# A change to a kernel

A Trainium2 kernel in raw Bass. Each change is traced through the code before it is run; then its result is given, and at the end why.

## The inputs

From the reference program:

~~~python
kernel_name = 'mk_xattn_seq_d2_seqx_r4_44d6f7'
~~~

The reference program's inputs, by name, type and shape:

~~~text
x: float32 [2, 512, 320]
ctx_768: float32 [2, 1024, 192]
L0_xattn_Wq: float32 [320, 320]
L0_xattn_Wk: float32 [192, 320]
L0_xattn_Wv: float32 [192, 320]
L0_xattn_Wq_ca: float32 [4, 320]
L0_xattn_Wk_ca: float32 [192, 320]
L0_xattn_Wv_ca: float32 [192, 320]
L0_xattn_Wout: float32 [320, 320]
L0_xattn_b_out: float32 [320]
L1_xattn_n1_g: float32 [320]
L1_xattn_n1_b: float32 [320]
L1_xattn_q1: float32 [320, 320]
L1_xattn_k1: float32 [320, 320]
L1_xattn_v1: float32 [320, 320]
L1_xattn_o1_w: float32 [320, 320]
L1_xattn_o1_b: float32 [320]
L1_xattn_n2_g: float32 [320]
L1_xattn_n2_b: float32 [320]
L1_xattn_q2: float32 [320, 320]
L1_xattn_k2: float32 [192, 320]
L1_xattn_v2: float32 [192, 320]
L1_xattn_o2_w: float32 [320, 320]
L1_xattn_o2_b: float32 [320]
L1_xattn_n3_g: float32 [320]
L1_xattn_n3_b: float32 [320]
L1_xattn_ff_w1: float32 [320, 2560]
L1_xattn_ff_b1: float32 [2560]
L1_xattn_ff_w2: float32 [1280, 320]
L1_xattn_ff_b2: float32 [320]
~~~

## The kernel

This version passes the check below.

~~~python
import numpy as np
import concourse.bass as bass
from concourse import mybir
F32 = mybir.dt.float32
F32R = mybir.dt.float32r
ALU = mybir.AluOpType
ACT = mybir.ActivationFunctionType
AX = mybir.AxisListType
B, SQ, D = 2, 512, 320
SK, DC = 1024, 192
TOK = B * SQ
TT = TOK // 128
FTILES = [(0, 128), (128, 128), (256, 64)]
KF = len(FTILES)
CT, CP = 2, 96
NCA = 4
UQ = DC
H0, D0 = 8, 40
H1, D1 = 20, 16
FF = 4 * D
FT = FF // 128
EPS = 1e-5
RING = 4
PRING = 4
SBANKS = (4, 5, 6)
OBANK = 7
class Attention:
    def __init__(self, name, heads, d, width, terms_q, terms_k, nq, qt, keys, lead):
        self.name, self.heads, self.d = name, heads, d
        self.width = width
        self.g = 128 // width
        self.pairs = self.g // 2
        self.groups = B * heads // self.g
        self.terms_q, self.terms_k = terms_q, terms_k
        self.rows = d * len(terms_q)
        self.nq, self.qt, self.nqt = nq, qt, nq // qt
        self.keys = keys
        self.kt = -(-keys // 128)
        self.size = [min(128, keys - 128 * t) for t in range(self.kt)]
        self.chunks = [(c, min(512, keys - c)) for c in range(0, keys, 512)]
        self.items = [(j, q, c) for j in range(self.g) for q in range(self.nqt) for c in range(len(self.chunks))]
        self.per_step = len(self.items) // self.kt
        self.lead = lead
        self.cols = self.g * self.nqt
        self.scale = float(d) ** -0.5
        self.loops = (self.groups - 2) // 3
        assert self.kt < lead < 2 * self.kt + 1 and len(self.items) % self.kt == 0
HH_L = (0, 0, 1)
H_LH = (0, 1, 0)
HHLL = (0, 0, 1, 1)
HLHL = (0, 1, 0, 1)
A_MAIN = Attention("main", H0, D0, 64, HH_L, H_LH, SQ, 128, SK - NCA, 11)
A_CA = Attention("ca", H0, D0, 64, HH_L, H_LH, UQ, 96, SQ, 6)
A_SELF = Attention("self", H1, D1, 32, HHLL, HLHL, SQ, 128, SQ, 6)
A_CROSS = Attention("cross", H1, D1, 32, HHLL, HLHL, SQ, 128, SK, 11)
class At:
    def __init__(self, loop, off):
        self.loop, self.off = loop, off
        self.slot = off % 3
    def plus(self, k):
        return At(self.loop, self.off + k)
    def times(self, per, k=0):
        return self.loop * (3 * per) + (self.off * per + k)
    def turn(self, per, k=0):
        return self.loop * per + ((self.off // 3 + 1) * per + k)
def build(nc, ins, out_dram):
    at = [16512]
    def place(name, shape, dt=F32, offset=None):
        size = int(np.prod(shape[1:])) * 4
        if offset is None:
            offset = at[0]
            at[0] += -(-size // 32) * 32
        return nc.alloc_sbuf_tensor_at(name, shape, dt, offset=offset)
    def region(size):
        start = at[0]
        at[0] += size
        return start
    ident = place("ident", [128, 128])
    params = place("params", [128, 38])
    brows = place("brows", [128, 4, D])
    onehot = place("onehot", [CP, 2, SQ])
    hmask = place("hmask", [128, KF, H0 * NCA])
    w_s0 = place("w_s0", [128, KF, D])
    w_s1 = place("w_s1", [128, KF, D])
    w_s2 = place("w_s2", [128, KF, D])
    w_pad_a = place("w_pad_a", [128, 5, D])
    w_pad_b = place("w_pad_b", [128, 5, D])
    act_t = place("act_t", [128, KF, TOK])
    resid = place("resid", [128, TT, D])
    r1 = region(max(16384 + 4 * 2560 + 2 * 2560, 20480 + 6144))
    ctx_t = place("ctx_t", [CP, CT, B * SK], offset=r1)
    w_k0 = place("w_k0", [CP, CT, D], offset=r1 + 16384)
    w_v0 = place("w_v0", [CP, CT, D], offset=r1 + 18944)
    w_k2 = place("w_k2", [CP, CT, D], offset=r1 + 21504)
    w_v2 = place("w_v2", [CP, CT, D], offset=r1 + 24064)
    w_kca = place("w_kca", [CP, CT, D], offset=r1 + 26624)
    w_vca = place("w_vca", [CP, CT, D], offset=r1 + 29184)
    out_t = place("out_t", [128, 10, SQ], offset=r1)
    ca_t = place("ca_t", [128, 8, UQ], offset=r1 + 20480)
    r2 = region(3 * 8192 + 3 * 16384 + 3 * 4096 + PRING * 4096)
    q_st = [place(f"q_st{s}", [128, 2048], F32R, offset=r2 + 8192 * s) for s in range(3)]
    k_st = [place(f"k_st{s}", [128, 4096], F32R, offset=r2 + 24576 + 16384 * s) for s in range(3)]
    v_st = [place(f"v_st{s}", [128, 8, 128], F32, offset=r2 + 73728 + 4096 * s) for s in range(3)]
    probs = place("probs", [128, PRING, 2, SQ], F32, offset=r2 + 86016)
    w_ff1 = place("w_ff1", [128, KF, 2 * FF], F32, offset=r2)
    w_ff2 = place("w_ff2", [128, FT, D], F32, offset=r2 + 30720)
    ff_t = place("ff_t", [128, FT, TOK], F32, offset=r2 + 43520)
    gelu = place("gelu", [128, 2, SQ], F32, offset=r2 + 84480)
    split = place("split", [128, RING, 2, SQ], F32R, offset=r2 + 86016)
    r4 = region(4096)
    vpad0 = place("vpad0", [128, 2, H0, 64], offset=r4)
    ep3 = place("ep3", [32, B, SQ], offset=r4)
    vpad1 = place("vpad1", [128, 2, H1, 32])
    maxp = place("maxp", [128, 3, 32])
    negm = place("negm", [128, 3, 16])
    msplit = place("msplit", [16, 3, 2, 128], F32R)
    r5 = region(2048)
    turned = place("turned", [128, SQ], offset=r5)
    back = place("back", [128, SQ])
    recip = place("recip", [128, 32])
    ca_nat = place("ca_nat", [NCA, B, DC], offset=r5)
    r6 = region(2560)
    xhat = place("xhat", [128, 2, D], offset=r6)
    wqca = place("wqca", [NCA, D], offset=r6)
    q2t = place("q2t", [128, KF, UQ], offset=r6)
    stats = place("stats", [128, 6])
    mv = place("mv", [128, TT, 2])
    rstd = place("rstd", [128, TT])
    std = place("std", [128, TT])
    eps = place("eps", [128, 1])
    kbd = place("kbd", [128, B, KF, H0, NCA])
    vbd = place("vbd", [128, B, KF, H0, NCA])
    vw = place("vw", [32, B, D], offset=r1 + 26624)
    p3 = place("p3", [CP, B, 2, 32], offset=r1 + 29184)
    s3 = place("s3", [CP, 2, 32], offset=r1 + 29696)
    assert at[0] <= 229344, at[0]
    PS = nc.alloc_psum_tensor("PS", [128, 8, 512], F32)
    def dram(name, shape):
        return nc.dram_tensor(name, shape, F32, kind="Internal").ap()
    q0_d, x0_d = dram("q0_d", [2, B * D, SQ]), dram("x0_d", [2, B * D, SQ])
    k0_d, cq_d = dram("k0_d", [2, B * D, SK]), dram("cq_d", [2, B * D, UQ])
    q1_d, k1_d = dram("q1_d", [2, B * D, SQ]), dram("k1_d", [2, B * D, SQ])
    q2_d, k2_d = dram("q2_d", [2, B * D, SQ]), dram("k2_d", [2, B * D, SK])
    v0_d, vx_d = dram("v0_d", [8, 128, 8, 128]), dram("vx_d", [8, 128, 4, 128])
    v1_d, v2_d = dram("v1_d", [10, 128, 4, 128]), dram("v2_d", [10, 128, 8, 128])
    count = [0]
    def sem(name):
        count[0] += 1
        return nc.alloc_semaphore(name)
    loads = {
        "a": [(act_t, "x_t"), (w_s0, "Wq"), (ctx_t, "ctx_t"), (w_k0, "Wk"), (w_v0, "Wv")],
        "b": [(resid, "x"), (w_k2, "k2"), (w_v2, "v2"), (w_kca, "Wk_ca"), (w_vca, "Wv_ca"), (w_s1, "Wout"),
              (wqca, "Wq_ca"), (ca_nat, "ca"), (hmask, "hmask"), (ident, "ident"), (onehot, "onehot"),
              (params, "params"), (w_pad_a, "Wout_g"), (w_pad_b, "Wq_g"), (w_s2, "v1")],
    }
    loaded_a, loaded_b = sem("loaded_a"), sem("loaded_b")
    ALL_A, ALL_B = 16 * len(loads["a"]), 16 * (len(loads["b"]) + 1)
    def rows_of(dst, b, m, c, n):
        f0, fn = FTILES[m]
        return dst[:, b * D + f0:b * D + f0 + fn, c:c + n].rearrange("t f n -> f t n")
    def feat_job(w, parts, ktiles, src, m, b, c, n, dst):
        f0, fn = FTILES[m]
        return dict(kind="s", mm=[(w[0:p, k, f0:f0 + fn], src(k, p)) for k, p in zip(range(ktiles), parts)],
                    m=fn, n=n, src=None, dst=rows_of(dst, b, m, c, n))
    XP = [128, 128, 64]
    CPS = [CP, CP]
    def x_cols(b):
        return lambda k, p: act_t[0:p, k, b * SQ:(b + 1) * SQ]
    def c_cols(b, c):
        return lambda k, p: ctx_t[0:p, k, b * SK + c:b * SK + c + 512]
    def v_job(mm, layer, dst, b, t):
        return dict(kind="v", mm=mm, layer=layer, src=None,
                    dst=dst[b * (4 if layer == 0 else 5):(b + 1) * (4 if layer == 0 else 5), :, t, :]
                    .rearrange("g p c -> p g c"))
    def first_jobs():
        jobs = []
        for b in range(B):
            jobs += [feat_job(w_s0, XP, KF, x_cols(b), m, b, 0, SQ, q0_d) for m in range(KF)]
            jobs += [dict(kind="s", mm=None, m=FTILES[m][1], n=SQ, src=x_cols(b)(m, FTILES[m][1]),
                          dst=rows_of(x0_d, b, m, 0, SQ)) for m in range(KF)]
            for c in (0, 512):
                jobs += [feat_job(w_k0, CPS, CT, c_cols(b, c), m, b, c, 512, k0_d) for m in range(KF)]
            jobs += [dict(kind="s", mm=[(wqca[:, FTILES[m][0]:FTILES[m][0] + FTILES[m][1]], ca_nat[:, b, :])],
                          m=FTILES[m][1], n=UQ, src=None, dst=rows_of(cq_d, b, m, 0, UQ)) for m in range(KF)]
            for t in range(8):
                jobs.append(v_job([(ctx_t[0:CP, k, b * SK + t * 128:b * SK + t * 128 + 128], w_v0[0:CP, k, :])
                                   for k in range(CT)], 0, v0_d, b, t))
            for t in range(4):
                j = v_job(None, 0, vx_d, b, t)
                j["src"] = resid[:, b * 4 + t, :]
                jobs.append(j)
        for b in range(B):
            for c in (0, 512):
                jobs += [feat_job(w_k2, CPS, CT, c_cols(b, c), m, b, c, 512, k2_d) for m in range(KF)]
            for t in range(8):
                jobs.append(v_job([(ctx_t[0:CP, k, b * SK + t * 128:b * SK + t * 128 + 128], w_v2[0:CP, k, :])
                                   for k in range(CT)], 1, v2_d, b, t))
        return jobs
    def self_jobs():
        jobs = []
        for b in range(B):
            for m in range(KF):
                jobs.append(feat_job(w_s0, XP, KF, x_cols(b), m, b, 0, SQ, q1_d))
                jobs.append(feat_job(w_s1, XP, KF, x_cols(b), m, b, 0, SQ, k1_d))
            for t in range(4):
                jobs.append(v_job([(act_t[0:p, k, (b * 4 + t) * 128:(b * 4 + t + 1) * 128], w_s2[0:p, k, :])
                                   for k, p in enumerate(XP)], 1, v1_d, b, t))
        return jobs
    def cross_jobs():
        return [feat_job(w_s0, XP, KF, x_cols(b), m, b, 0, SQ, q2_d) for b in range(B) for m in range(KF)]
    class Projection:
        def __init__(self, name, jobs):
            self.jobs, ns, nv, nm = [], 0, 0, 0
            for j in jobs:
                if j["kind"] == "s":
                    j["i"], ns = ns, ns + 1
                    if j["mm"]:
                        nm += 1
                        j["mm_count"] = nm
                else:
                    j["i"], nv = nv, nv + 1
                    if j["mm"]:
                        nm += 1
                        j["mm_count"] = nm
                self.jobs.append(j)
            self.ns, self.nv = ns, nv
            self.product = sem(name + "_product")
            self.high = sem(name + "_high")
            self.low = sem(name + "_low")
            self.padded = sem(name + "_padded")
            self.stored = [sem(f"{name}_stored{s}") for s in range(RING)]
            self.vstored = [sem(f"{name}_vstored{s}") for s in range(2)]
        def wait_stored(self, eng):
            for s in range(RING):
                n = len(range(s, self.ns, RING))
                if n:
                    eng.wait_ge(self.stored[s], 16 * n)
            for s in range(2):
                n = len(range(s, self.nv, 2))
                if n:
                    eng.wait_ge(self.vstored[s], 16 * n)
    first = Projection("first", first_jobs())
    selfp = Projection("selfp", self_jobs())
    crossp = Projection("crossp", cross_jobs())
    def split_bank(j):
        return PS[0:j["m"], j["i"] % RING, 0:j["n"]]
    def value_bank(j):
        return PS[:, 4 + j["i"] % 2, 0:D]
    def pe_projection(pe, ph):
        for j in ph.jobs:
            if not j["mm"]:
                continue
            if j["kind"] == "s":
                if j["i"] >= RING:
                    pe.wait_ge(ph.low, j["i"] - RING + 1)
                o = split_bank(j)
            else:
                if j["i"] >= 2:
                    pe.wait_ge(ph.padded, j["i"] - 2 + 1)
                o = value_bank(j)
            for k, (w, a) in enumerate(j["mm"]):
                mm = nc.tensor.matmul(o, w, a, start=(k == 0), stop=(k == len(j["mm"]) - 1))
            mm.then_inc(ph.product, 1)
    def act_projection(act, ph):
        for j in ph.jobs:
            if j["mm"]:
                act.wait_ge(ph.product, j["mm_count"])
            i = j["i"]
            if j["kind"] == "s":
                if i >= RING:
                    act.wait_ge(ph.stored[i % RING], 16 * (i // RING))
                nc.scalar.copy(split[0:j["m"], i % RING, 0, 0:j["n"]],
                               split_bank(j) if j["mm"] else j["src"]).then_inc(ph.high, 1)
            else:
                if i >= 2:
                    act.wait_ge(ph.vstored[i % 2], 16 * (i // 2))
                s = value_bank(j) if j["mm"] else j["src"]
                if j["layer"] == 0:
                    v = s.rearrange("p (h d) -> p h d", d=D0)
                    nc.scalar.copy(vpad0[:, i % 2, :, 0:31], v[:, :, 0:31])
                    nc.scalar.copy(vpad0[:, i % 2, :, 32:41], v[:, :, 31:40]).then_inc(ph.padded, 1)
                else:
                    nc.scalar.copy(vpad1[:, i % 2, :, 0:D1],
                                   s.rearrange("p (h d) -> p h d", d=D1)).then_inc(ph.padded, 1)
    def dve_projection(dve, ph):
        for j in ph.jobs:
            if j["kind"] == "s":
                i = j["i"]
                dve.wait_ge(ph.high, i + 1)
                nc.vector.tensor_tensor(split[0:j["m"], i % RING, 1, 0:j["n"]],
                                        split_bank(j) if j["mm"] else j["src"],
                                        split[0:j["m"], i % RING, 0, 0:j["n"]].bitcast(F32),
                                        ALU.subtract).then_inc(ph.low, 1)
    def sp_projection(sp, ph):
        for j in ph.jobs:
            i = j["i"]
            if j["kind"] == "s":
                sp.wait_ge(ph.low, i + 1)
                sp.dma_start(j["dst"], split[0:j["m"], i % RING, :, 0:j["n"]].bitcast(F32)).then_inc(
                    ph.stored[i % RING], 16)
            else:
                sp.wait_ge(ph.padded, i + 1)
                pad = vpad0 if j["layer"] == 0 else vpad1
                sp.dma_start(j["dst"], pad[:, i % 2, :, :].rearrange("p h w -> p (h w)").rearrange(
                    "p (g c) -> p g c", c=128)).then_inc(ph.vstored[i % 2], 16)
    for a, (qd, kd, vd, dest) in ((A_MAIN, (q0_d, k0_d, v0_d, out_t)), (A_CA, (cq_d, x0_d, vx_d, ca_t)),
                                  (A_SELF, (q1_d, k1_d, v1_d, out_t)), (A_CROSS, (q2_d, k2_d, v2_d, out_t))):
        a.qd, a.kd, a.vd, a.dest = qd, kd, vd, dest
        n = a.name
        a.qk_loaded = [sem(f"{n}_qk_loaded{s}") for s in range(3)]
        a.v_loaded = [sem(f"{n}_v_loaded{s}") for s in range(3)]
        a.m_loaded = [sem(f"{n}_m_loaded{s}") for s in range(3)]
        a.ones = sem(f"{n}_ones")
        a.score = sem(f"{n}_score")
        a.score_free = sem(f"{n}_score_free")
        a.neg_ready = sem(f"{n}_neg_ready")
        a.m_high = sem(f"{n}_m_high")
        a.pair = sem(f"{n}_pair")
        a.exp = sem(f"{n}_exp")
        a.used = sem(f"{n}_used")
        a.out_read = sem(f"{n}_out_read")
        a.norm = sem(f"{n}_norm")
        a.out_back = sem(f"{n}_out_back")
        a.out_done = sem(f"{n}_out_done")
    def q_view(a, s):
        return q_st[s][:, 0:a.g * a.nq].rearrange("p (j n) -> p j n", j=a.g)
    def k_view(a, s):
        kw = SK if a.keys > SQ else SQ
        return k_st[s][:, 0:a.g * kw].rearrange("p (j n) -> p j n", j=a.g)
    def item_index(a, g, i):
        if isinstance(g.loop, int) and g.loop * 3 + g.off == 0:
            return i, i % 3
        k = i - 1 + (1 if i >= a.per_step else 0)
        per = len(a.items) + 1
        return g.times(per, k), (g.off * per + k) % 3
    def flip_index(a, g):
        per = len(a.items) + 1
        last = isinstance(g.loop, int) and g.loop * 3 + g.off == a.groups - 1
        k = per - 1 + (0 if last else a.per_step)
        return g.times(per, k), (g.off * per + k) % 3
    def max_step(a, g, t):
        n = g.loop * 3 + g.off if isinstance(g.loop, int) else None
        ended = g.plus(-1) if t == 0 and n != 0 and (n is None or n <= a.groups) else None
        if n is not None and n >= a.groups:
            return (ended if n == a.groups else None), []
        return ended, [(i, a.items[i]) for i in range(t * a.per_step, (t + 1) * a.per_step)]
    def ahead(a, g, t):
        return g.plus((t + a.lead) // a.kt), (t + a.lead) % a.kt
    def run_groups(eng, a, body):
        with eng.Fori(0, a.loops) as r:
            for u in range(3):
                body(At(r, u))
        for n in range(3 * a.loops, a.groups):
            body(At(n // 3, n % 3))
    def sp_attention(sp, a, before):
        before.wait_stored(sp)
        sp.wait_ge(a.ones, 1)
        kw = SK if a.keys > SQ else SQ
        rows = a.g * a.d
        def load_qk(g):
            r0 = g.times(rows)
            s = g.slot
            for t, part in enumerate(a.terms_q):
                sp.dma_start(q_view(a, s)[t * a.d:(t + 1) * a.d, :, :].bitcast(F32),
                             a.qd[part, bass.ds(r0, rows), 0:a.nq].rearrange("(j d) n -> d j n", j=a.g)).then_inc(
                    a.qk_loaded[s], 16)
            for t, part in enumerate(a.terms_k):
                sp.dma_start(k_view(a, s)[t * a.d:(t + 1) * a.d, :, :].bitcast(F32),
                             a.kd[part, bass.ds(r0, rows), 0:kw].rearrange("(j d) n -> d j n", j=a.g)).then_inc(
                    a.qk_loaded[s], 16)
        def load_v(g):
            n = g.times(1)
            sp.dma_start(v_st[g.slot][:, 0:a.kt, :],
                         a.vd[bass.ds(n, 1), :, 0:a.kt, :].rearrange("o p t c -> (o p) t c")).then_inc(
                a.v_loaded[g.slot], 16)
        def load_m(g):
            sp.wait_ge(a.score_free, 3 + flip_index(a, g)[0] + 1)
            for part in range(2):
                sp.dma_start(q_st[g.slot][a.rows + part:a.rows + part + 1, 0:a.g * a.nq].bitcast(F32).rearrange(
                    "o (c n) -> o c n", n=a.qt), msplit[0:a.cols, g.slot, part, 0:a.qt].bitcast(F32)).then_inc(
                    a.m_loaded[g.slot], 16)
        for n in range(3):
            load_qk(At(n // 3, n % 3))
            load_v(At(n // 3, n % 3))
        load_m(At(0, 0))
        def body(g):
            load_m(g.plus(1))
            sp.wait_ge(a.pair, g.times(a.kt * a.pairs, a.kt * a.pairs))
            load_qk(g.plus(3))
            sp.wait_ge(a.used, g.times(a.kt * a.pairs, PRING + a.kt * a.pairs))
            load_v(g.plus(3))
        loops = (a.groups - 3) // 3
        with sp.Fori(0, loops) as r:
            for u in range(3):
                body(At(r, u))
        for n in range(3 * loops, a.groups - 1):
            if n + 3 < a.groups:
                body(At(n // 3, n % 3))
            else:
                load_m(At((n + 1) // 3, (n + 1) % 3))
    def pe_attention(pe, a):
        steps = a.kt * a.pairs
        pe.sem_inc(a.used, PRING)
        def maxima(g, t):
            ended, items = max_step(a, g, t)
            for i, (j, q, c) in items:
                k, bank = item_index(a, g, i)
                if i == 0:
                    pe.wait_ge(a.qk_loaded[g.slot], g.turn(16 * 2 * len(a.terms_q)))
                pe.wait_ge(a.score_free, k + 1)
                c0, cn = a.chunks[c]
                nc.tensor.matmul(PS[0:a.qt, SBANKS[bank], 0:cn],
                                 q_view(a, g.slot)[0:a.rows, j, q * a.qt:(q + 1) * a.qt],
                                 k_view(a, g.slot)[0:a.rows, j, c0:c0 + cn],
                                 start=True, stop=True).then_inc(a.score, 1)
            if ended is not None:
                k, bank = flip_index(a, ended)
                pe.wait_ge(a.neg_ready, ended.times(1, 1))
                pe.wait_ge(a.score_free, k + 1)
                nc.tensor.transpose(PS[0:a.cols, SBANKS[bank], 0:a.qt],
                                    negm[0:a.qt, ended.slot, 0:a.cols],
                                    ident[0:a.qt, 0:a.qt]).then_inc(a.score, 1)
        def scores(g, t):
            sz = a.size[t]
            if t == 0:
                pe.wait_ge(a.m_loaded[g.slot], g.turn(32))
            for p in range(a.pairs):
                q = g.times(steps, t * a.pairs + p)
                bank = 2 * ((g.off * steps + t * a.pairs + p) % 2)
                pe.wait_ge(a.exp, q + 1)
                for half in range(2):
                    j = 2 * p + half
                    mm = nc.tensor.matmul(PS[0:sz, bank + half, 0:a.nq],
                                          k_view(a, g.slot)[0:a.rows + 2, j, t * 128:t * 128 + sz],
                                          q_view(a, g.slot)[0:a.rows + 2, j, :], start=True, stop=True)
                mm.then_inc(a.pair, 1)
        def values(g, t):
            sz, w = a.size[t], a.width
            if t == 0:
                pe.wait_ge(a.v_loaded[g.slot], g.turn(16))
                pe.wait_ge(a.out_read, g.times(1, 1))
            for p in range(a.pairs):
                q = g.times(steps, t * a.pairs + p)
                slot = (g.off * steps + t * a.pairs + p) % PRING
                pe.wait_ge(a.exp, q + 3)
                for half in range(2):
                    j = 2 * p + half
                    mm = nc.tensor.matmul(PS[w * j:w * j + w, OBANK, 0:a.nq],
                                          v_st[g.slot][0:sz, t, w * j:w * j + w],
                                          probs[0:sz, slot, half, 0:a.nq],
                                          start=(t == 0), stop=(t == a.kt - 1), tile_position=(0, w * j))
                mm.then_inc(a.used, 1)
        for x in range(a.lead):
            maxima(At(x // a.kt // 3, x // a.kt % 3), x % a.kt)
        scores(At(0, 0), 0)
        def body(g):
            last = isinstance(g.loop, int) and g.loop * 3 + g.off == a.groups - 1
            for t in range(a.kt):
                if t + 1 < a.kt:
                    scores(g, t + 1)
                elif not last:
                    scores(g.plus(1), 0)
                maxima(*ahead(a, g, t))
                values(g, t)
        run_groups(pe, a, body)
    def act_attention(act, a):
        act.sem_inc(a.exp, 2)
        def body(g):
            steps = a.kt * a.pairs
            for t in range(a.kt):
                for p in range(a.pairs):
                    x = g.off * steps + t * a.pairs + p
                    q = g.times(steps, t * a.pairs + p)
                    act.wait_ge(a.pair, q + 1)
                    act.wait_ge(a.used, q + 1)
                    nc.scalar.activation(probs[0:a.size[t], x % PRING, :, 0:a.nq],
                                         PS[0:a.size[t], 2 * (x % 2):2 * (x % 2) + 2, 0:a.nq],
                                         ACT.Exp, scale=a.scale).then_inc(a.exp, 1)
        run_groups(act, a, body)
    def dve_attention(dve, a):
        steps = a.kt * a.pairs
        nch = len(a.chunks)
        dve.sem_inc(a.score_free, 3)
        dve.sem_inc(a.out_read, 1)
        dve.sem_inc(a.out_back, 1)
        def maxima(g, t):
            ended, items = max_step(a, g, t)
            if ended is not None:
                k = item_index(a, ended, len(a.items) - 1)[0]
                dve.wait_ge(a.score_free, 3 + k + 1)
                nc.vector.tensor_reduce(negm[0:a.qt, ended.slot, 0:a.cols],
                                        maxp[0:a.qt, ended.slot, 0:a.cols * nch].rearrange("p (c k) -> p c k", k=nch),
                                        AX.X, ALU.max, negate=True).then_inc(a.neg_ready, 1)
            for i, (j, q, c) in items:
                k, bank = item_index(a, g, i)
                dve.wait_ge(a.score, k + 1)
                nc.vector.tensor_reduce(maxp[0:a.qt, g.slot, i:i + 1], PS[0:a.qt, SBANKS[bank], 0:a.chunks[c][1]],
                                        AX.X, ALU.max).then_inc(a.score_free, 1)
            if ended is not None:
                k, bank = flip_index(a, ended)
                dve.wait_ge(a.score, k + 1)
                src = PS[0:a.cols, SBANKS[bank], 0:a.qt]
                nc.vector.tensor_copy(msplit[0:a.cols, ended.slot, 0, 0:a.qt], src).then_inc(a.m_high, 1)
                dve.wait_ge(a.m_high, ended.times(1, 1))
                nc.vector.tensor_tensor(msplit[0:a.cols, ended.slot, 1, 0:a.qt], src,
                                        msplit[0:a.cols, ended.slot, 0, 0:a.qt].bitcast(F32),
                                        ALU.subtract).then_inc(a.score_free, 1)
        for x in range(a.lead):
            maxima(At(x // a.kt // 3, x // a.kt % 3), x % a.kt)
        def body(g):
            for t in range(a.kt):
                maxima(*ahead(a, g, t))
            dve.wait_ge(a.used, g.times(steps, PRING + steps))
            dve.wait_ge(a.out_back, g.times(1, 1))
            nc.vector.transpose(turned[:, 0:a.nq], PS[:, OBANK, 0:a.nq]).then_inc(a.out_read, 1)
            dve.wait_ge(a.out_read, g.times(1, 2))
            view = turned[:, 0:a.nq].rearrange("p (b r) -> p b r", r=32)
            nc.vector.reciprocal(recip[:, 0:a.nq // 32], view[:, :, 31]).then_inc(a.norm, 1)
            dve.wait_ge(a.norm, g.times(2, 1))
            nc.vector.tensor_tensor(view, view, recip[:, 0:a.nq // 32].rearrange("p (b o) -> p b o", o=1)
                                    .to_broadcast([128, a.nq // 32, 32]), ALU.mult).then_inc(a.norm, 1)
            dve.wait_ge(a.norm, g.times(2, 2))
            dve.wait_ge(a.out_done, g.times(1, 1))
            nc.vector.transpose(back[:, 0:a.nq], turned[:, 0:a.nq]).then_inc(a.out_back, 1)
        run_groups(dve, a, body)
    def pool_outputs(pool, a):
        pool.sem_inc(a.out_done, 1)
        def body(g):
            pool.wait_ge(a.out_back, g.times(1, 2))
            nc.gpsimd.tensor_copy(a.dest[:, bass.ds(g.times(1), 1), 0:a.nq],
                                  back[:, 0:a.nq].rearrange("p (o n) -> p o n", o=1)).then_inc(a.out_done, 1)
        run_groups(pool, a, body)
        pool.wait_ge(a.out_done, 1 + a.groups)
    def pool_ones(pool, a, previous):
        if previous is not None:
            pool.wait_ge(previous.pair, previous.groups * previous.kt * previous.pairs)
        for s in range(3):
            first_row = a.rows // 32 * 32
            m = nc.gpsimd.memset(k_st[s][first_row:128, :].bitcast(F32), 1.0)
        m.then_inc(a.ones, 1)
        pool.wait_ge(a.ones, 1)
    ca_prod, ca_evac = sem("ca_prod"), sem("ca_evac")
    ca_chain = sem("ca_chain")
    ca_ready = sem("ca_ready")
    def pe_ca_weights(pe):
        pe.wait_ge(first.low, first.ns)
        pe.wait_ge(first.padded, first.nv)
        for b in range(B):
            for i, w in enumerate((w_kca, w_vca)):
                for m, (f0, fn) in enumerate(FTILES):
                    for k in range(CT):
                        c0 = b * SK + SK - NCA
                        mm = nc.tensor.matmul(PS[0:fn, 6 * 0 + 2 * b + i, 4 * m:4 * m + 4], w[0:CP, k, f0:f0 + fn],
                                              ctx_t[0:CP, k, c0:c0 + NCA], start=(k == 0), stop=(k == CT - 1))
                mm.then_inc(ca_prod, 1)
        pe.wait_ge(ca_evac, 4)
        for b in range(B):
            for m, (f0, fn) in enumerate(FTILES):
                mm = nc.tensor.matmul(PS[0:32, 4 + b, 0:D], vbd[0:fn, b, m, :, :].rearrange("p h t -> p (h t)"),
                                      w_s1[0:fn, m, :], start=(m == 0), stop=(m == KF - 1))
            mm.then_inc(ca_prod, 1)
    def dve_ca_weights(dve):
        for b in range(B):
            for i, dst in enumerate((kbd, vbd)):
                dve.wait_ge(ca_prod, 2 * b + i + 1)
                for m, (f0, fn) in enumerate(FTILES):
                    o = nc.vector.tensor_tensor(dst[0:fn, b, m, :, :],
                                                hmask[0:fn, m, :].rearrange("p (h t) -> p h t", t=NCA),
                                                PS[0:fn, 2 * b + i, 4 * m:4 * m + 4].rearrange(
                                                    "p (o t) -> p o t", o=1).to_broadcast([fn, H0, NCA]), ALU.mult)
                o.then_inc(ca_evac, 1)
        for b in range(B):
            dve.wait_ge(ca_prod, 4 + b + 1)
            nc.vector.tensor_copy(vw[:, b, :], PS[0:32, 4 + b, 0:D]).then_inc(ca_evac, 1)
    def pe_ca_tail(pe):
        for b in range(B):
            pe.wait_ge(A_CA.out_done, 1 + A_CA.groups)
            if b:
                pe.wait_ge(ca_ready, 5 * b)
            for m, (f0, fn) in enumerate(FTILES):
                for g in range(4):
                    mm = nc.tensor.matmul(PS[0:fn, m, 0:UQ], w_pad_b[:, g, f0:f0 + fn], ca_t[:, b * 4 + g, :],
                                          start=(g == 0), stop=(g == 3))
                mm.then_inc(ca_prod, 1)
            pe.wait_ge(ca_ready, 5 * b + 3)
            for h in range(2):
                for m, (f0, fn) in enumerate(FTILES):
                    mm = nc.tensor.matmul(PS[0:CP, 3, 32 * h:32 * h + 32], q2t[0:fn, m, 96 * h:96 * h + 96],
                                          kbd[0:fn, b, m, :, :].rearrange("p h t -> p (h t)"),
                                          start=(m == 0), stop=(m == KF - 1))
            mm.then_inc(ca_prod, 1)
            pe.wait_ge(ca_evac, 6 + 2 * b + 2)
            for h in range(2):
                mm = nc.tensor.matmul(PS[0:32, 4, 0:SQ], p3[:, b, h, :], onehot[:, h, :],
                                      start=(h == 0), stop=(h == 1))
            mm.then_inc(ca_prod, 1)
    def act_ca_tail(act):
        for b in range(B):
            for m, (f0, fn) in enumerate(FTILES):
                act.wait_ge(ca_prod, 6 + 5 * b + m + 1)
                nc.scalar.copy(q2t[0:fn, m, :], PS[0:fn, m, 0:UQ]).then_inc(ca_ready, 1)
            act.wait_ge(ca_evac, 6 + 2 * b + 1)
            nc.scalar.activation(p3[:, b, :, :], s3[:, :, :], ACT.Exp, scale=A_CA.scale).then_inc(ca_ready, 1)
            act.wait_ge(ca_prod, 6 + 5 * b + 5)
            nc.scalar.copy(ep3[:, b, :], PS[0:32, 4, 0:SQ]).then_inc(ca_ready, 1)
    def dve_ca_tail(dve):
        for b in range(B):
            dve.wait_ge(ca_prod, 6 + 5 * b + 4)
            view = "p h (g t) -> p (h g) t"
            s_in = PS[0:CP, 3, 0:64].rearrange("p (g t) -> p g t", t=NCA)
            m16 = recip[0:CP, 0:16]
            nc.vector.tensor_reduce(m16, s_in, AX.X, ALU.max).then_inc(ca_chain, 1)
            dve.wait_ge(ca_chain, 3 * b + 1)
            nc.vector.tensor_tensor(s3[:, :, :].rearrange(view, t=NCA), s_in,
                                    m16.rearrange("p (g o) -> p g o", o=1).to_broadcast([CP, 16, NCA]),
                                    ALU.subtract).then_inc(ca_evac, 1)
            dve.wait_ge(ca_ready, 5 * b + 4)
            e = p3[:, b, :, :].rearrange(view, t=NCA)
            nc.vector.tensor_reduce(recip[0:CP, 16:32], e, AX.X, ALU.add).then_inc(ca_chain, 1)
            dve.wait_ge(ca_chain, 3 * b + 2)
            nc.vector.reciprocal(recip[0:CP, 0:16], recip[0:CP, 16:32]).then_inc(ca_chain, 1)
            dve.wait_ge(ca_chain, 3 * b + 3)
            nc.vector.tensor_tensor(e, e, recip[0:CP, 0:16].rearrange("p (g o) -> p g o", o=1)
                                    .to_broadcast([CP, 16, NCA]), ALU.mult).then_inc(ca_evac, 1)
    class Join:
        def __init__(self, name, groups, w, bias, norm, ca):
            self.name, self.groups, self.w, self.bias, self.norm, self.ca = name, groups, w, bias, norm, ca
            self.biased = sem(name + "_biased")
            self.product = sem(name + "_product")
            self.added = sem(name + "_added")
            self.chain = sem(name + "_chain")
            self.root = sem(name + "_root")
            self.normed = sem(name + "_normed")
            self.flipped = sem(name + "_flipped")
            self.ready = sem(name + "_ready")
    join0 = Join("join0", 4, w_pad_a, 0, 0, True)
    join1 = Join("join1", 5, w_pad_b, 1, 1, False)
    join2 = Join("join2", 5, w_pad_a, 2, 2, False)
    def pool_bias(pool, jn):
        for t in range(TT):
            o = nc.gpsimd.tensor_tensor(resid[:, t, :], resid[:, t, :], brows[:, jn.bias, :], ALU.add)
        o.then_inc(jn.biased, 1)
    def pe_join(pe, jn, a):
        pe.wait_ge(a.out_done, 1 + a.groups)
        if jn.ca:
            pe.wait_ge(ca_ready, 10)
        def product(t):
            b, c = t // 4, (t % 4) * 128
            if t >= 4:
                pe.wait_ge(jn.added, t - 3)
            for g in range(jn.groups):
                mm = nc.tensor.matmul(PS[:, t % 4, 0:D], out_t[:, b * jn.groups + g, c:c + 128], jn.w[:, g, :],
                                      start=(g == 0), stop=(g == jn.groups - 1 and not jn.ca))
            if jn.ca:
                mm = nc.tensor.matmul(PS[:, t % 4, 0:D], ep3[:, b, c:c + 128], vw[:, b, :], start=False, stop=True)
            mm.then_inc(jn.product, 1)
        def flip(t):
            pe.wait_ge(jn.normed, t + 1)
            if t >= 4:
                pe.wait_ge(jn.ready, t - 3)
            for m, (f0, fn) in enumerate(FTILES):
                mm = nc.tensor.transpose(PS[0:fn, 4 + t % 4, 128 * m:128 * m + 128], xhat[:, t % 2, f0:f0 + fn],
                                         ident[:, :])
            mm.then_inc(jn.flipped, 1)
        for t in range(TT + 2):
            if t < TT:
                product(t)
            if t >= 2:
                flip(t - 2)
    def dve_join(dve, jn):
        dve.wait_ge(jn.biased, 1)
        for t in range(TT):
            dve.wait_ge(jn.product, t + 1)
            nc.vector.tensor_tensor(resid[:, t, :], PS[:, t % 4, 0:D], resid[:, t, :], ALU.add).then_inc(jn.added, 1)
            dve.wait_ge(jn.added, t + 1)
            nc.vector.bn_stats(stats[:, :], resid[:, t, :]).then_inc(jn.chain, 1)
            dve.wait_ge(jn.chain, 3 * t + 1)
            nc.vector.bn_aggr(mv[:, t, :], stats[:, :]).then_inc(jn.chain, 1)
            dve.wait_ge(jn.chain, 3 * t + 2)
            dve.wait_ge(jn.root, t + 1)
            nc.vector.reciprocal(rstd[:, t:t + 1], std[:, t:t + 1]).then_inc(jn.chain, 1)
            dve.wait_ge(jn.chain, 3 * t + 3)
            if t >= 2:
                dve.wait_ge(jn.flipped, t - 1)
            nc.vector.tensor_scalar(xhat[:, t % 2, :], resid[:, t, :], mv[:, t, 0:1], rstd[:, t:t + 1],
                                    ALU.subtract, ALU.mult).then_inc(jn.normed, 1)
    def act_join(act, jn):
        def flipped(t):
            act.wait_ge(jn.flipped, t + 1)
            for m, (f0, fn) in enumerate(FTILES):
                c = 6 * jn.norm + m
                o = nc.scalar.activation(act_t[0:fn, m, t * 128:(t + 1) * 128],
                                         PS[0:fn, 4 + t % 4, 128 * m:128 * m + 128], ACT.Identity,
                                         bias=params[0:fn, c + 3:c + 4], scale=params[0:fn, c:c + 1])
            o.then_inc(jn.ready, 1)
        for t in range(TT + 1):
            if t < TT:
                act.wait_ge(jn.chain, 3 * t + 2)
                nc.scalar.activation(std[:, t:t + 1], mv[:, t, 1:2], ACT.Sqrt, bias=eps[:, :]).then_inc(jn.root, 1)
            if t:
                flipped(t - 1)
    ff_loaded, ff_product, ff_gelu, ff_inner = sem("ff_loaded"), sem("ff_product"), sem("ff_gelu"), sem("ff_inner")
    ff_biased, ff_down, ff_out, out_stored = sem("ff_biased"), sem("ff_down"), sem("ff_out"), sem("out_stored")
    def pe_ff(pe):
        pe.wait_ge(join2.ready, TT)
        pe.wait_ge(ff_loaded, 32)
        for half in range(B):
            for m in range(FT):
                i = half * FT + m
                if i >= 2:
                    pe.wait_ge(ff_inner, i - 1)
                for part in range(2):
                    f0 = part * FF + m * 128
                    for k, p in enumerate(XP):
                        mm = nc.tensor.matmul(PS[:, 2 * (i % 2) + part, :], w_ff1[0:p, k, f0:f0 + 128],
                                              act_t[0:p, k, half * SQ:(half + 1) * SQ], start=(k == 0), stop=(k == 2))
                mm.then_inc(ff_product, 1)
        for t in range(TT):
            pe.wait_ge(ff_inner, FT * (t // 4 + 1))
            if t >= 4:
                pe.wait_ge(ff_out, t - 3)
            for m in range(FT):
                mm = nc.tensor.matmul(PS[:, 4 + t % 4, 0:D], ff_t[:, m, t * 128:(t + 1) * 128], w_ff2[:, m, :],
                                      start=(m == 0), stop=(m == FT - 1))
            mm.then_inc(ff_down, 1)
    def act_ff(act):
        for i in range(B * FT):
            act.wait_ge(ff_product, i + 1)
            if i >= 2:
                act.wait_ge(ff_inner, i - 1)
            c = 18 + FT + i % FT
            nc.scalar.activation(gelu[:, i % 2, :], PS[:, 2 * (i % 2) + 1, :], ACT.Gelu,
                                 bias=params[:, c:c + 1]).then_inc(ff_gelu, 1)
    def dve_ff(dve):
        for i in range(B * FT):
            m, half = i % FT, i // FT
            dve.wait_ge(ff_gelu, i + 1)
            nc.vector.scalar_tensor_tensor(out=ff_t[:, m, half * SQ:(half + 1) * SQ], in0=PS[:, 2 * (i % 2), :],
                                           scalar=params[:, 18 + m:19 + m], in1=gelu[:, i % 2, :],
                                           op0=ALU.add, op1=ALU.mult).then_inc(ff_inner, 1)
        dve.wait_ge(ff_biased, 1)
        for t in range(TT):
            dve.wait_ge(ff_down, t + 1)
            nc.vector.tensor_tensor(resid[:, t, :], PS[:, 4 + t % 4, 0:D], resid[:, t, :], ALU.add).then_inc(ff_out, 1)
    pads_zero, pads_set = sem("pads_zero"), sem("pads_set")
    block = nc.Block()
    with block:
        @block.sync
        def _(sp):
            for dst, name in loads["a"]:
                sp.dma_start(dst[:], ins[name]).then_inc(loaded_a, 16)
            for dst, name in loads["b"]:
                sp.dma_start(dst[:], ins[name]).then_inc(loaded_b, 16)
            sp.dma_start(brows[:].rearrange("p a d -> p (a d)"), ins["brows"].partition_broadcast(128)).then_inc(loaded_b, 16)
            sp_projection(sp, first)
            sp_attention(sp, A_MAIN, first)
            sp.wait_ge(ca_evac, 6)
            for dst, name in ((w_s0, "q1"), (w_s1, "k1")):
                sp.dma_start(dst[:], ins[name]).then_inc(loaded_b, 16)
            sp_attention(sp, A_CA, first)
            sp.wait_ge(ca_prod, 6 + 10)
            sp.dma_start(w_pad_b[:], ins["o1_g"]).then_inc(loaded_b, 16)
            sp.wait_ge(join0.product, TT)
            sp.dma_start(w_pad_a[:], ins["o2_g"]).then_inc(loaded_b, 16)
            sp_projection(sp, selfp)
            sp.wait_ge(selfp.padded, selfp.nv)
            sp.dma_start(w_s0[:], ins["q2"]).then_inc(loaded_b, 16)
            sp_attention(sp, A_SELF, selfp)
            sp_projection(sp, crossp)
            sp_attention(sp, A_CROSS, crossp)
            sp.wait_ge(A_CROSS.out_done, 1 + A_CROSS.groups)
            sp.dma_start(w_ff1[:], ins["ff_w1"]).then_inc(ff_loaded, 16)
            sp.dma_start(w_ff2[:], ins["ff_w2"]).then_inc(ff_loaded, 16)
            for t in range(TT):
                sp.wait_ge(ff_out, t + 1)
                sp.dma_start(out_dram[t * 128:(t + 1) * 128, :], resid[:, t, :]).then_inc(out_stored, 16)
            sp.wait_ge(out_stored, 16 * TT)
        @block.tensor
        def _(pe):
            pe.wait_ge(loaded_a, ALL_A)
            pe.wait_ge(loaded_b, ALL_B)
            pe_projection(pe, first)
            pe_ca_weights(pe)
            pe.wait_ge(ca_evac, 6)
            pe_attention(pe, A_MAIN)
            pe.wait_ge(A_MAIN.out_read, 1 + A_MAIN.groups)
            pe_attention(pe, A_CA)
            pe_ca_tail(pe)
            pe_join(pe, join0, A_MAIN)
            pe.wait_ge(loaded_b, ALL_B + 16 * 4)
            pe.wait_ge(join0.ready, TT)
            pe_projection(pe, selfp)
            pe.wait_ge(selfp.low, selfp.ns)
            pe.wait_ge(selfp.padded, selfp.nv)
            pe_attention(pe, A_SELF)
            pe_join(pe, join1, A_SELF)
            pe.wait_ge(loaded_b, ALL_B + 16 * 5)
            pe.wait_ge(join1.ready, TT)
            pe_projection(pe, crossp)
            pe.wait_ge(crossp.low, crossp.ns)
            pe_attention(pe, A_CROSS)
            pe_join(pe, join2, A_CROSS)
            pe_ff(pe)
        @block.scalar
        def _(act):
            act.wait_ge(loaded_a, ALL_A)
            act.wait_ge(loaded_b, ALL_B)
            act.wait_ge(pads_set, 1)
            act_projection(act, first)
            act_attention(act, A_MAIN)
            act_attention(act, A_CA)
            act_ca_tail(act)
            act_join(act, join0)
            act_projection(act, selfp)
            act_attention(act, A_SELF)
            act_join(act, join1)
            act_projection(act, crossp)
            act_attention(act, A_CROSS)
            act_join(act, join2)
            act_ff(act)
        @block.vector
        def _(dve):
            dve.wait_ge(loaded_a, ALL_A)
            dve.wait_ge(loaded_b, ALL_B)
            dve_projection(dve, first)
            dve_ca_weights(dve)
            dve_attention(dve, A_MAIN)
            dve_attention(dve, A_CA)
            dve_ca_tail(dve)
            dve_join(dve, join0)
            dve_projection(dve, selfp)
            dve_attention(dve, A_SELF)
            dve_join(dve, join1)
            dve_projection(dve, crossp)
            dve_attention(dve, A_CROSS)
            dve_join(dve, join2)
            dve_ff(dve)
        @block.gpsimd
        def _(pool):
            nc.gpsimd.memset(eps[:], EPS)
            nc.gpsimd.memset(vpad0[:], 0.0)
            nc.gpsimd.memset(vpad1[:], 0.0).then_inc(pads_zero, 1)
            pool.wait_ge(pads_zero, 1)
            nc.gpsimd.memset(vpad0[:, :, :, 31:32], 1.0)
            nc.gpsimd.memset(vpad0[:, :, :, 63:64], 1.0)
            nc.gpsimd.memset(vpad1[:, :, :, 31:32], 1.0).then_inc(pads_set, 1)
            pool.wait_ge(pads_set, 1)
            pool_ones(pool, A_MAIN, None)
            pool.wait_ge(first.padded, first.nv)
            pool.wait_ge(loaded_b, ALL_B)
            pool_bias(pool, join0)
            pool_outputs(pool, A_MAIN)
            pool_ones(pool, A_CA, A_MAIN)
            pool_outputs(pool, A_CA)
            pool_ones(pool, A_SELF, A_CA)
            pool.wait_ge(join0.normed, TT)
            pool_bias(pool, join1)
            pool_outputs(pool, A_SELF)
            pool_ones(pool, A_CROSS, A_SELF)
            pool.wait_ge(join1.normed, TT)
            pool_bias(pool, join2)
            pool_outputs(pool, A_CROSS)
            pool.wait_ge(join2.normed, TT)
            for t in range(TT):
                o = nc.gpsimd.tensor_tensor(resid[:, t, :], resid[:, t, :], brows[:, 3, :], ALU.add)
            o.then_inc(ff_biased, 1)
def kernel(**inputs):
    import numpy as _np
    import concourse.bacc as _bacc
    from concourse import mybir as _mybir
    from concourse.bass_utils import run_bass_kernel_spmd as _run
    i = {k: _np.asarray(v) for k, v in inputs.items()}
    def tiles(a, p=128):
        n = -(-a.shape[0] // p)
        full = _np.zeros((n * p, a.shape[1]), a.dtype)
        full[:a.shape[0]] = a
        return full.reshape(n, p, a.shape[1]).transpose(1, 0, 2)
    def by_group(w, heads, d, width):
        g = 128 // width
        full = _np.zeros((heads // g, 128, w.shape[1]), w.dtype)
        for h in range(heads):
            r = width * (h % g)
            full[h // g, r:r + min(d, 31)] = w[h * d:h * d + min(d, 31)]
            if d > 31:
                full[h // g, r + 32:r + 32 + d - 31] = w[h * d + 31:(h + 1) * d]
        if heads // g < 5:
            full = _np.concatenate([full, _np.zeros((5 - heads // g, 128, w.shape[1]), w.dtype)])
        return full.transpose(1, 0, 2)
    x = i["x"].reshape(TOK, D)
    ctx = i["ctx_768"].reshape(B * SK, DC)
    L0, L1 = "L0_xattn_", "L1_xattn_"
    f32 = x.dtype
    one = _np.zeros((UQ, SQ), f32)
    one[_np.linspace(0, DC - 1, SQ).astype(_np.int64), _np.arange(SQ)] = 1.0
    mask = _np.zeros((D, H0, NCA), f32)
    for h in range(H0):
        mask[h * D0:(h + 1) * D0, h] = 1.0
    cols = [tiles(i[L1 + n][:, None])[:, :, 0] for n in ("n1_g", "n1_b", "n2_g", "n2_b", "n3_g", "n3_b", "ff_b1")]
    feed = {
        "x_t": tiles(x.T), "x": tiles(x), "ctx_t": tiles(ctx.T, CP),
        "ca": i["ctx_768"][:, SK - NCA:].transpose(1, 0, 2),
        "Wq": tiles(i[L0 + "Wq"]), "Wout": tiles(i[L0 + "Wout"]),
        "Wk": tiles(i[L0 + "Wk"], CP), "Wv": tiles(i[L0 + "Wv"], CP),
        "Wk_ca": tiles(i[L0 + "Wk_ca"], CP), "Wv_ca": tiles(i[L0 + "Wv_ca"], CP), "Wq_ca": i[L0 + "Wq_ca"],
        "Wq_g": by_group(i[L0 + "Wq"], H0, D0, 64), "Wout_g": by_group(i[L0 + "Wout"], H0, D0, 64),
        "q1": tiles(i[L1 + "q1"]), "k1": tiles(i[L1 + "k1"]), "v1": tiles(i[L1 + "v1"]), "q2": tiles(i[L1 + "q2"]),
        "k2": tiles(i[L1 + "k2"], CP), "v2": tiles(i[L1 + "v2"], CP),
        "o1_g": by_group(i[L1 + "o1_w"], H1, D1, 32), "o2_g": by_group(i[L1 + "o2_w"], H1, D1, 32),
        "ff_w1": tiles(i[L1 + "ff_w1"]), "ff_w2": tiles(i[L1 + "ff_w2"]),
        "params": _np.concatenate(cols, axis=1),
        "brows": _np.concatenate([i[L0 + "b_out"], i[L1 + "o1_b"], i[L1 + "o2_b"], i[L1 + "ff_b2"]]),
        "onehot": tiles(one, CP), "hmask": tiles(mask.reshape(D, H0 * NCA)), "ident": _np.eye(128, dtype=f32),
    }
    nc = _bacc.Bacc("TRN2", target_bir_lowering=False, num_devices=1)
    arrays, args = {}, {}
    for name, a in feed.items():
        a = _np.ascontiguousarray(a)
        arrays[f"in_{name}"] = a
        args[name] = nc.dram_tensor(f"in_{name}", a.shape, _mybir.dt.from_np(a.dtype), kind="ExternalInput").ap()
    out = nc.dram_tensor("out_0", (TOK, D), _mybir.dt.float32, kind="ExternalOutput").ap()
    build(nc, args, out)
    r = _run(nc, [arrays], core_ids=[0])
    return r.results[0]["out_0"].reshape(B, SQ, D)
~~~

## The check

Each version is built for the chip and then run in the instruction-level simulator with its race detector on. The run must end, and the outputs must be finite and agree with the reference within bounds. A version can fail by a data race, a semaphore race, a deadlock, NaN or inf, wrong values, a read of memory that it has not written, or a refusal by the build. The simulator fills memory that was never written with NaN and refuses most reads of bytes that still belong to an earlier tile.

## Change 1, to the kernel above

~~~diff
--- before.py
+++ after.py
@@ -32,7 +32,7 @@
         self.pairs = self.g // 2
         self.groups = B * heads // self.g
         self.terms_q, self.terms_k = terms_q, terms_k
-        self.rows = d * len(terms_q)
+        self.rows = max(96, d * len(terms_q))
         self.nq, self.qt, self.nqt = nq, qt, nq // qt
         self.keys = keys
         self.kt = -(-keys // 128)
@@ -310,7 +310,6 @@
         a.qk_loaded = [sem(f"{n}_qk_loaded{s}") for s in range(3)]
         a.v_loaded = [sem(f"{n}_v_loaded{s}") for s in range(3)]
         a.m_loaded = [sem(f"{n}_m_loaded{s}") for s in range(3)]
-        a.ones = sem(f"{n}_ones")
         a.score = sem(f"{n}_score")
         a.score_free = sem(f"{n}_score_free")
         a.neg_ready = sem(f"{n}_neg_ready")
@@ -322,6 +321,7 @@
         a.norm = sem(f"{n}_norm")
         a.out_back = sem(f"{n}_out_back")
         a.out_done = sem(f"{n}_out_done")
+    A_MAIN.ones, A_SELF.ones = sem("main_ones"), sem("self_ones")
     def q_view(a, s):
         return q_st[s][:, 0:a.g * a.nq].rearrange("p (j n) -> p j n", j=a.g)
     def k_view(a, s):
@@ -352,9 +352,12 @@
                 body(At(r, u))
         for n in range(3 * a.loops, a.groups):
             body(At(n // 3, n % 3))
-    def sp_attention(sp, a, before):
+    def sp_attention(sp, a, before, previous):
         before.wait_stored(sp)
-        sp.wait_ge(a.ones, 1)
+        if a is A_MAIN:
+            sp.wait_ge(a.ones, 1)
+        if a is A_SELF:
+            sp.wait_ge(a.ones, 2)
         kw = SK if a.keys > SQ else SQ
         rows = a.g * a.d
         def load_qk(g):
@@ -380,7 +383,13 @@
                     "o (c n) -> o c n", n=a.qt), msplit[0:a.cols, g.slot, part, 0:a.qt].bitcast(F32)).then_inc(
                     a.m_loaded[g.slot], 16)
         for n in range(3):
+            if previous is not None:
+                last = max(x for x in range(previous.groups) if x % 3 == n) + 1
+                steps = previous.kt * previous.pairs
+                sp.wait_ge(previous.pair, last * steps)
             load_qk(At(n // 3, n % 3))
+            if previous is not None:
+                sp.wait_ge(previous.used, PRING + last * steps)
             load_v(At(n // 3, n % 3))
         load_m(At(0, 0))
         def body(g):
@@ -531,14 +540,18 @@
                                   back[:, 0:a.nq].rearrange("p (o n) -> p o n", o=1)).then_inc(a.out_done, 1)
         run_groups(pool, a, body)
         pool.wait_ge(a.out_done, 1 + a.groups)
-    def pool_ones(pool, a, previous):
-        if previous is not None:
-            pool.wait_ge(previous.pair, previous.groups * previous.kt * previous.pairs)
+    def pool_rows(pool, a):
+        filled = a.d * len(a.terms_q)
         for s in range(3):
-            first_row = a.rows // 32 * 32
-            m = nc.gpsimd.memset(k_st[s][first_row:128, :].bitcast(F32), 1.0)
+            m = nc.gpsimd.memset(k_st[s][96:128, :].bitcast(F32), 1.0)
         m.then_inc(a.ones, 1)
         pool.wait_ge(a.ones, 1)
+        if filled < 96:
+            for s in range(3):
+                nc.gpsimd.memset(k_st[s][filled:96, :].bitcast(F32), 0.0)
+                m = nc.gpsimd.memset(q_st[s][filled:96, :].bitcast(F32), 0.0)
+            m.then_inc(a.ones, 1)
+            pool.wait_ge(a.ones, 2)
     ca_prod, ca_evac = sem("ca_prod"), sem("ca_evac")
     ca_chain = sem("ca_chain")
     ca_ready = sem("ca_ready")
@@ -753,11 +766,11 @@
                 sp.dma_start(dst[:], ins[name]).then_inc(loaded_b, 16)
             sp.dma_start(brows[:].rearrange("p a d -> p (a d)"), ins["brows"].partition_broadcast(128)).then_inc(loaded_b, 16)
             sp_projection(sp, first)
-            sp_attention(sp, A_MAIN, first)
+            sp_attention(sp, A_MAIN, first, None)
             sp.wait_ge(ca_evac, 6)
             for dst, name in ((w_s0, "q1"), (w_s1, "k1")):
                 sp.dma_start(dst[:], ins[name]).then_inc(loaded_b, 16)
-            sp_attention(sp, A_CA, first)
+            sp_attention(sp, A_CA, first, A_MAIN)
             sp.wait_ge(ca_prod, 6 + 10)
             sp.dma_start(w_pad_b[:], ins["o1_g"]).then_inc(loaded_b, 16)
             sp.wait_ge(join0.product, TT)
@@ -765,9 +778,9 @@
             sp_projection(sp, selfp)
             sp.wait_ge(selfp.padded, selfp.nv)
             sp.dma_start(w_s0[:], ins["q2"]).then_inc(loaded_b, 16)
-            sp_attention(sp, A_SELF, selfp)
+            sp_attention(sp, A_SELF, selfp, A_CA)
             sp_projection(sp, crossp)
-            sp_attention(sp, A_CROSS, crossp)
+            sp_attention(sp, A_CROSS, crossp, A_SELF)
             sp.wait_ge(A_CROSS.out_done, 1 + A_CROSS.groups)
             sp.dma_start(w_ff1[:], ins["ff_w1"]).then_inc(ff_loaded, 16)
             sp.dma_start(w_ff2[:], ins["ff_w2"]).then_inc(ff_loaded, 16)
@@ -845,18 +858,17 @@
             nc.gpsimd.memset(vpad0[:, :, :, 63:64], 1.0)
             nc.gpsimd.memset(vpad1[:, :, :, 31:32], 1.0).then_inc(pads_set, 1)
             pool.wait_ge(pads_set, 1)
-            pool_ones(pool, A_MAIN, None)
+            pool_rows(pool, A_MAIN)
             pool.wait_ge(first.padded, first.nv)
             pool.wait_ge(loaded_b, ALL_B)
             pool_bias(pool, join0)
             pool_outputs(pool, A_MAIN)
-            pool_ones(pool, A_CA, A_MAIN)
             pool_outputs(pool, A_CA)
-            pool_ones(pool, A_SELF, A_CA)
+            pool.wait_ge(A_CA.pair, A_CA.groups * A_CA.kt * A_CA.pairs)
+            pool_rows(pool, A_SELF)
             pool.wait_ge(join0.normed, TT)
             pool_bias(pool, join1)
             pool_outputs(pool, A_SELF)
-            pool_ones(pool, A_CROSS, A_SELF)
             pool.wait_ge(join1.normed, TT)
             pool_bias(pool, join2)
             pool_outputs(pool, A_CROSS)
~~~

### Trace

1. Hunks, in order.
- `self.rows = max(96, ...)`: MAIN and CA stay at 120, while SELF and CROSS go from 64 to 96. This feeds the matmul row ranges and the `load_m` rows.
- The `a.ones` loop line goes; `main_ones` and `self_ones` are created.
- `sp_attention` gains `previous`, and the `ones` waits remain for MAIN (1) and SELF (2) only.
- The prologue of three loads gains waits on `previous.pair` and `previous.used`, touching `q_st`, `k_st`, `v_st`.
- `pool_ones` becomes `pool_rows`: ones in `k_st` 96:128, and zeros in `k_st` and `q_st` rows filled:96.
- The SP calls pass `None`, `A_MAIN`, `A_CA`, `A_SELF`.
- Pool calls `pool_rows` for MAIN and SELF only, the latter behind a wait on `A_CA.pair`.

2. Names. Is `.ones` read on an object that lacks it? `sp_attention` reads it under `if a is A_MAIN` and `if a is A_SELF`, and `pool_rows` is called for those two. CA and CROSS never reach it. `last` and `steps` are set in the first `if` and used in the second under the same condition. Two semaphores fewer are allocated, and no memory is added.

3. Operand legality. New memsets: `k_st[s][96:128]` (start 96, 32 partitions), then `k_st[s][64:96]` and `q_st[s][64:96]` (start 64, 32 partitions). All are SBUF, on Pool, through a float32 view. The matmuls now contract over 96 rows (maxima) and 98 rows (scores), starting at partition 0; both are under 128.

4. MAIN and CA rows. `filled` = 120, so only 96:128 of `k_st` is set to 1. SP waits `ones >= 1`, then `load_qk` writes rows 0:120. Rows 120 and 121 stay 1. In CA, `load_qk` again writes 3 × 40 = 120 rows, so rows 120 and 121 keep their ones over all 4096 columns. `load_m` writes `q_st` rows 120 and 121, as before.

5. SELF and CROSS rows. `load_qk` writes 4 × 16 = 64 rows. Score reads `[0:98]`: rows 0:64 hold data, 64:96 are zero on both sides, 96:98 of `k_st` are ones, and 96:98 of `q_st` come from `load_m` at `a.rows + part`. Do CA leftovers survive anywhere? CA left key data in rows 64:120; the memsets cover 64:128 on all columns. `q_st` 64:96 is cleared over 2048 columns, which is g·nq = 4·512 exactly. CROSS uses `k_view` of 4·1024 = 4096 columns, all covered. SELF never writes `k_st` rows above 63, so ones and zeros last into CROSS. Maxima over 96 rows add zero products, so the values are unchanged.

6. `pool_rows(A_SELF)` against CA. Pool waits `A_CA.pair >= 8·4·1 = 32`, every CA score. CA maxima were issued earlier on TensorE, and the Trainium skill's page "TensorE: Matmul & The Clock Gate" says matmuls start and complete in program order. CA loads were each awaited by PE through `qk_loaded` and `m_loaded` before those scores. Is there a load past group 7? `loops` = 1 loads groups 3 to 5, and n = 3, 4 load 6 and 7; none is left over. The new write to `q_st` therefore has all CA readers and writers behind it. In the other direction, SP's SELF loads wait `ones >= 2`. Only the last memset of each batch increments, but each Q7 core takes Pool instructions in its own order and completion needs all eight, so the last one covers the earlier ones.

7. Early CA loads. MAIN has 8 groups and steps 8. For n = 0 the last group is 6, so `last` = 7 and `pair >= 56`. For n = 1 the last group is 7, `pair >= 64`. For n = 2 the last group is 5, `pair >= 48`. Group g's scores raise `pair` from 8g+1 to 8(g+1), so each threshold means that slot's last score is complete. Maxima of the same group precede its scores. For `v_st`, `used` starts at PRING = 4 and the wait is 4 + 56 = 60 for slot 0, then 68 and 52. Each closes over the slot's last `values` product. The DRAM sources were covered by `first.wait_stored`.

8. The same arithmetic for the others. SELF after CA: steps 4, `last` 7, 8, 6 → `pair` 28, 32, 24. CROSS after SELF: 10 groups, steps 8, `last` 10, 8, 9 → 80, 64, 72. The slot-0 groups are 0, 3, 6, 9, so 10 is right. All thresholds are within the totals 32 and 80.

9. What went with the removed `pool_ones(A_CA, A_MAIN)`? It sat after `MAIN.out_done` reached 9 and gated CA's loads, so it ordered all of CA after MAIN's output chain. Buffers that leaned on it:
- `back`: CA's first write waits `CA.out_done >= 1`, raised by `pool.sem_inc` after `pool.wait_ge(a.out_done, 1 + a.groups)` of MAIN. Closed.
- `turned`: CA's first transpose waits `out_back >= 1`, which DVE's own `sem_inc` supplies, so that wait proves nothing about MAIN's last `back` transpose reading `turned`. Is anything else between? CA's prologue (lead 6, kt 4) reaches x = 4, where group 0 ends and DVE waits `score_free >= 3 + k + 1`, raised by a CA reduce issued after MAIN's last transpose. VectorE's queue is strict FIFO and the reduce's increment comes at its completion. That puts the old read behind the wait.
- `recip`: MAIN's last multiply is awaited by `norm` 2g+2.
- `msplit`: CA's copy into a slot follows a CA flip on PE, and PE had already waited every MAIN `m_loaded`.
- PSUM bank 7: `pe.wait_ge(A_MAIN.out_read, 1 + A_MAIN.groups)` is still printed. Banks 0–3: PE's `values` waits covered all MAIN exps. `probs`: `CA.used` gets its PRING from PE after that same `out_read` wait.

10. Removed `pool_ones(A_CROSS, A_SELF)`: Pool still waits `SELF.out_done` 11 and `join1.normed` before going on. CROSS's `out_done` seed follows those. PE and DVE pass through join1 and crossp in between.

11. Deadlock. CA's slot 1 `load_v` blocks SP until MAIN's last `values`. Does PE need SP for that? SP has issued all MAIN loads and `load_m` up to group 7 by then. DVE, ACT and Pool need nothing of SP there. For SELF, SP waits `ones >= 2`, and Pool needs only CA to finish, while join0's bias came earlier. No cycle appears.

12. Early SP loads against `load_m` of CA: `load_m(At(0, 0))` waits CA's `score_free` for flip 0, which comes after PE has left MAIN, so `q_st` rows 120 and 121 are no longer read by MAIN.

13. Weighing. No fault was found. The riskiest new access is the CA prologue load into slots while MAIN still runs, closed by `sp.wait_ge(previous.pair, last * steps)` and `sp.wait_ge(previous.used, PRING + last * steps)`. The next is reuse of `turned`, closed by DVE's wait on its own `score_free`. The forecast is that the version passes with unchanged values.

Verdict before the run: it passes the check (chance of passing: 88 in 100).

### Result

The version passed the check.

## Why change 1 passed

A near version failed with a data race:

~~~text
RaceCondition: Single-core race (core 0)
WRITE(q_st0_70) without proper synchronization with prior op READ(q_st0_70) which is PE instruction #521, but this WRITE is only synchronized with PE instructions through #518. The current op is SDMA packets on HWDGE queue of SP (qSPDynamicHW) engines 0,1,2,3,4,5,6,7,8,9 (#177 on engine 0).
Prior Instruction I-1768 :  PE Matmult wait:S[main_exp]>=56 out=[dt.float32@PS_set+1024:[[4096, 124], [1, 512]]] in=[dt.float32r@q_st0_70_set:[[2048, 122], [1, 512]], dt.float32r@k_st0_73_set+896:[[4096, 122], [1, 124]]] start_tensor_calc=True stop_tensor_calc=True tile_size=(128, 128) tile_position=(0, 0) 
[cut]
~~~

From that version to this one:

~~~diff
--- before.py
+++ after.py
@@ -353,5 +353,5 @@
         for n in range(3 * a.loops, a.groups):
             body(At(n // 3, n % 3))
-    def sp_attention(sp, a, before):
+    def sp_attention(sp, a, before, previous):
         before.wait_stored(sp)
         if a is A_MAIN:
@@ -384,5 +384,11 @@
                     a.m_loaded[g.slot], 16)
         for n in range(3):
+            if previous is not None:
+                last = max(x for x in range(previous.groups) if x % 3 == n) + 1
+                steps = previous.kt * previous.pairs
+                sp.wait_ge(previous.pair, last * steps)
             load_qk(At(n // 3, n % 3))
+            if previous is not None:
+                sp.wait_ge(previous.used, PRING + last * steps)
             load_v(At(n // 3, n % 3))
         load_m(At(0, 0))
@@ -761,9 +767,9 @@
             sp.dma_start(brows[:].rearrange("p a d -> p (a d)"), ins["brows"].partition_broadcast(128)).then_inc(loaded_b, 16)
             sp_projection(sp, first)
-            sp_attention(sp, A_MAIN, first)
+            sp_attention(sp, A_MAIN, first, None)
             sp.wait_ge(ca_evac, 6)
             for dst, name in ((w_s0, "q1"), (w_s1, "k1")):
                 sp.dma_start(dst[:], ins[name]).then_inc(loaded_b, 16)
-            sp_attention(sp, A_CA, first)
+            sp_attention(sp, A_CA, first, A_MAIN)
             sp.wait_ge(ca_prod, 6 + 10)
             sp.dma_start(w_pad_b[:], ins["o1_g"]).then_inc(loaded_b, 16)
@@ -773,7 +779,7 @@
             sp.wait_ge(selfp.padded, selfp.nv)
             sp.dma_start(w_s0[:], ins["q2"]).then_inc(loaded_b, 16)
-            sp_attention(sp, A_SELF, selfp)
+            sp_attention(sp, A_SELF, selfp, A_CA)
             sp_projection(sp, crossp)
-            sp_attention(sp, A_CROSS, crossp)
+            sp_attention(sp, A_CROSS, crossp, A_SELF)
             sp.wait_ge(A_CROSS.out_done, 1 + A_CROSS.groups)
             sp.dma_start(w_ff1[:], ins["ff_w1"]).then_inc(ff_loaded, 16)
~~~

The easiest place to break is the CA prologue, where `load_qk` and `load_v` overwrite slots that MAIN still reads. In the passing original, `pool_ones(pool, A_CA, A_MAIN)` ran after MAIN's `out_done` wait and then waited for all 64 `previous.pair` increments, and SP waited for `a.ones`. Change 1 removes that call and CA's `ones` wait. `sp.wait_ge(previous.pair, last * steps)` and `sp.wait_ge(previous.used, PRING + last * steps)` replace them.

The near version lacks both waits. Its message names a PE matmul reading `q_st0` after `S[main_exp]>=56`, with 124 output partitions and `k_st0` offset 896. From `q + 1 = 56`, q is 55: MAIN group 6, t = 7, half 0, slot 0. The writer is an SP DMA, likely the first CA `load_qk`: its slowest dimension of 40 splits over 10 engines, and engines 0 to 9 are listed. It was ordered only through PE #518, while the read is #521.

With the added lines slot 0 needs `pair >= 7 * 8 = 56`, which that score pair reaches on completion, and `used >= 60` before `v_st` is rewritten. The deciding rule, from the message and the code, is that where a slot's readers are PE matmuls and no drain or barrier stands between, as here, a DMA overwriting the slot must wait, directly or through another engine, on a completion increment at or after the slot's last reader.

On a chip. No chip run of this version is shown, and a pass in the simulator leaves that open.

The trace in hindsight. The forecast was right. Step 7 decided it: slots 0, 1 and 2 need `pair` 56, 64, 48 and `used` 60, 68, 52, and these recount correctly, as do step 8's 28, 32, 24 and 80, 64, 72. Step 9's inventory of what the removed call had protected also holds against the code. The result settles for the simulator the doubts over `turned`, `msplit`, early SP loads and a deadlock at slot 1's `load_v`. No step rested on left-out lines.

To carry over. When a whole-phase barrier before reloading shared slots is replaced, compute for each slot the last group of the previous phase that used it, and check that the DMA waits for that group's completion count, separately for the q/k readers and the v readers.
